# A change to a kernel

A Trainium2 kernel in raw Bass. Each change is traced through the code before it is run; then its result is given, and at the end why.

## The inputs

From the reference program:

~~~python
kernel_name = 'mk_gnn_resnorm_d2_gnn_r64_07ffb2'
~~~

The reference program's inputs, by name, type and shape:

~~~text
x: float32 [100000, 64]
src: int32 [50000]
dst: int32 [50000]
edge_attr_64: float32 [50000, 64]
edge_weight1: float32 [50000, 1]
node_vec1: float32 [100000, 1]
L0_gnn_Wq: float32 [64, 64]
L0_gnn_bq: float32 [64]
L0_gnn_W_src: float32 [64, 64]
L0_gnn_b_src: float32 [64]
L0_gnn_W_dst: float32 [64, 64]
L0_gnn_W_fc1: float32 [64, 64]
L0_gnn_b_fc1: float32 [64]
L0_gnn_W_fc2: float32 [64, 64]
L0_gnn_b_fc2: float32 [64]
L0_gnn_W_fc3: float32 [64, 64]
L0_gnn_b_fc3: float32 [64]
L0_gnn_W_kv: float32 [64, 128]
L0_gnn_b_kv: float32 [128]
L0_gnn_W_proj: float32 [64, 64]
L0_gnn_b_proj: float32 [64]
~~~

## The kernel

This version passes the check below. Parts that the changes do not touch are left out, as marked.

~~~python
import concourse.bass as bass
from concourse import mybir
from contextlib import ExitStack
F32, F16, I32 = mybir.dt.float32, mybir.dt.float16, mybir.dt.int32
ALU = mybir.AluOpType
ACT = mybir.ActivationFunctionType
AX = mybir.AxisListType.X
P = 128
C = 64
HEADS, HD = 4, 16
GROUP = 4
GE = GROUP * P
LO = 256
# ... lines 14 to 21 left out
class Pool2:
# ... lines 23 to 29 left out
    def sem(self, name):
        self.counters.append(self.nc.alloc_semaphore(f"{self.tag}_{name}"))
        return self.counters[-1]
    def sems(self, name, n=2):
        return [self.sem(f"{name}{k}") for k in range(n)]
    def passed(self, engine):
        if engine not in self.marks:
            self.marks[engine] = self.sem(f"passed_{engine}")
# ... lines 38 to 43 left out
class Steps:
    def __init__(self, eng, sem, base=0):
        self.eng, self.sem, self.base, self.n = eng, sem, base, 0
    def did(self, ins):
        ins.then_inc(self.sem, 1)
        self.n += 1
    def settle(self):
        self.eng.wait_ge(self.sem, self.base + self.n)
    def link(self, ins):
        self.did(ins)
        self.settle()
def need(eng, sem, value):
    if not (isinstance(value, int) and value == 0):
        eng.wait_ge(sem, value)
def repeat(eng, n, body):
    body(0)
    if n > 1:
        with eng.Fori(1, n) as i:
            body(i)
def setup(nc, k, d, io):
    T, HP, S = d["T"], d["HP"], d["S"]
# ... lines 65 to 87 left out
    after = t.sb("after", [P, 1])
# ... lines 89 to 91 left out
    loaded, wl, made, v_step, shifted, keyed, counted, summed = (
        t.sem(n) for n in ("loaded", "weights", "made", "v_step", "shifted", "keyed", "counted", "summed"))
    n_weights = 1 + 4 + 4 + 6 + 1 + 8 + 1 + 2 * GROUP
    with nc.Block() as block:
        @block.sync
        def _(sp):
# ... lines 98 to 100 left out
            sp.wait_ge(made, 1)
# ... lines 102 to 122 left out
        def _(g):
            nc.gpsimd.memset(k.w_kvx[:, :, :], 0.0)
            nc.gpsimd.memset(k.w_fc[:, :, :], 0.0)
            nc.gpsimd.memset(k.w_out[:, :, :], 0.0).then_inc(made, 1)
            nc.gpsimd.memset(k.ident[:, :], 0.0)
            nc.gpsimd.memset(k.ones[:, :], 1.0)
            nc.gpsimd.memset(tri[:, :], 1.0).then_inc(made, 1)
# ... lines 130 to 137 left out
            nc.gpsimd.memset(k.earlier[:, :], 1.0).then_inc(made, 1)
            g.wait_ge(made, 3)
            nc.gpsimd.affine_select(out=k.ident[:, :], in_=k.ident[:, :], compare_op=ALU.not_equal, fill=1.0,
                                    base=0, pattern=[[-1, P]], channel_multiplier=1)
            nc.gpsimd.affine_select(out=k.below[:, :], in_=tri[:, :], compare_op=ALU.is_gt, fill=0.0,
                                    base=0, pattern=[[1, P]], channel_multiplier=-1)
            last = k.earlier[:, GE - P:GE]
            nc.gpsimd.affine_select(out=last, in_=last, compare_op=ALU.is_gt, fill=0.0,
                                    base=0, pattern=[[-1, P]], channel_multiplier=1).then_inc(made, 1)
        @block.tensor
        def _(pe):
            pe.wait_ge(counted, 1)
            pe.wait_ge(made, 3)
            nc.tensor.matmul(ps[0:1, 0:4], k.ones[:, 0:1], drops[:, :], start=True, stop=True).then_inc(summed, 1)
        @block.vector
        def _(v):
            st = Steps(v, v_step)
# ... lines 155 to 161 left out
            st.did(nc.vector.tensor_tensor(drop[:, 1:T], key[:, 0:T - 1], key[:, 1:T], ALU.is_gt))
# ... lines 163 to 174 left out
class Digits:
    def __init__(self, nc, m, d, key):
        self.hi, self.lo = m.sb(f"hi_{key}", [P, d["T"]]), m.sb(f"lo_{key}", [P, d["T"]])
# ... lines 178 to 181 left out
def digits(nc, k, m, d, io, key):
    T, S = d["T"], d["S"]
# ... lines 184 to 191 left out
    loaded, step, stored = t.sem("loaded"), t.sem("step"), t.sem("stored")
    with nc.Block() as block:
        @block.sync
        def _(sp):
            sp.dma_start(ki[:, :], io[f"{key}_pt"]).then_inc(loaded, 16)
            sp.dma_start(ti[:, :], io[f"{key}_tp"]).then_inc(loaded, 16)
            sp.wait_ge(step, 2)
            sp.dma_start(g.hi_rows, hi16[:, :]).then_inc(stored, 16)
            sp.dma_start(g.key_rows, kf[:, :]).then_inc(stored, 16)
            sp.wait_ge(stored, 32)
        @block.vector
        def _(v):
            st = Steps(v, step)
# ... lines 205 to 210 left out
            nc.vector.tensor_copy(g.hi[:, :], dig[:, 0, :])
            nc.vector.tensor_copy(g.lo[:, :], dig[:, 1, :])
    t.close()
def one_hots(nc, k, g, at, lo_out, hi_out):
    nc.vector.tensor_scalar(lo_out, k.iota_lo[:, :], g.lo[:, bass.ds(at, 1)], None, ALU.is_equal)
    return nc.vector.tensor_scalar(hi_out, k.iota_hi[:, :, :], g.hi[:, bass.ds(at, 1)], None, ALU.is_equal)
class Counting:
    H = 14
    def __init__(self, nc, k, t, d, key):
# ... lines 220 to 223 left out
        self.hot, self.used = t.sem("count_hot"), t.sem("count_used")
    def vector(self, v, i, lo, hi):
        for j in range(lo, hi):
            if not isinstance(i, int) or i > 0:
# ... lines 228 to 230 left out
    def tensor(self, pe, i, lo, hi):
        for j in range(lo, hi):
            pe.wait_ge(self.hot, i * self.H + j + 1)
            for q in range(BLK):
                ins = self.nc.tensor.matmul(self.table[:, q * LO:(q + 1) * LO], self.hi1[:, j, q, :],
                                            self.lo1[:, j, :], start=False, stop=False, skip_group_check=True)
            ins.then_inc(self.used, 1)
def first_places(nc, k, t, d, key, counts, store_last):
    HP = d["HP"]
# ... lines 240 to 245 left out
    totals, based, step, last_ready, out_s = (t.sem(n) for n in ("totals", "based", "step", "last_ready", "out"))
    with nc.Block() as block:
        @block.vector
        def _(v):
            st = Steps(v, step)
# ... lines 251 to 254 left out
            st.did(nc.vector.tensor_tensor(start[:, :], run[:, :], count[:, :], ALU.subtract))
# ... lines 256 to 278 left out
class Messages:
    def __init__(self, nc, k, t, d, io):
# ... lines 281 to 293 left out
        self.s = {n: t.sems(n) for n in ("idx_in", "gathered", "x_used", "xT", "xT_sb", "tp", "out_ps", "out_used",
                                         "step", "pay_ready", "stored", "x_stored")}
        self.e = {n: t.sem(n) for n in ("ea_in", "h1_ps", "h1_sb", "h2_ps", "h2_sb", "w_ps", "w_sb", "kv_ps")}
        self.init = t.sem("init")
# ... lines 298 to 301 left out
    def attributes(self, sp, i):
        need(sp, self.e["h1_ps"], i)
        sp.sem_inc(self.t.passed("sp"), 1)
        sp.dma_start(self.ea[:, :], self.io["ea"][bass.ds(i, 1), :, :].rearrange("a p e -> p (a e)"))\
            .then_inc(self.e["ea_in"], 16)
    def sync(self, sp, i, next):
        for b in range(2):
            at = i * 2 * GROUP + b * GROUP
            need(sp, self.s["gathered"][b], i * 2 * GROUP * 16)
            sp.sem_inc(self.t.passed("sp"), 1)
            for side, key in enumerate(("src", "dst") if b == 0 else ("dst", "src")):
                sp.dma_start(self.idx[b][:, side, :], self.io[f"{key}_pt"][:, bass.ds(at, GROUP)])\
                    .then_inc(self.s["idx_in"][b], 16)
        if next:
            self.attributes(sp, i + 1)
    def gpsimd(self, g, i):
        for b in range(2):
            g.wait_ge(self.s["idx_in"][b], i * 32 + 32)
            need(g, self.s["x_used"][b], i)
            need(g, self.s["xT"][b], i)
# ... lines 322 to 328 left out
    def fc1(self, pe, i):
        pe.wait_ge(self.e["ea_in"], i * 16 + 16)
        need(pe, self.e["w_sb"], i)
# ... lines 332 to 341 left out
    def turn(self, pe, b, i):
        pe.wait_ge(self.s["gathered"][b], i * 128 + 128)
        if b == 0:
            need(pe, self.s["tp"][1], i)
        for q in range(GROUP):
            ins = self.nc.tensor.transpose(self.ps_x[b][:, q * P:(q + 1) * P], self.xg[b][:, q, :],
                                           self.k.ident[:, :])
        ins.then_inc(self.s["xT"][b], 1)
    def kv(self, pe, i):
        for b in range(2):
            pe.wait_ge(self.s["xT_sb"][b], i + 1)
            ins = self.nc.tensor.matmul(self.ps_x[0][:, :], self.k.w_kvx[:, b, :], self.xt[b][:, :], start=(b == 0),
                                        stop=(b == 1))
        ins.then_inc(self.e["kv_ps"], 1)
    def outputs(self, pe, b, i):
        pe.wait_ge(self.s["tp"][b], i + 1)
        if b == 0:
            need(pe, self.s["out_used"][1], i)
        else:
            pe.wait_ge(self.s["out_used"][0], i + 1)
        for q in range(GROUP):
            ins = self.nc.tensor.matmul(self.out_tile(q, 0, 3 * C), self.xt[b][:, q * P:(q + 1) * P],
                                        self.k.w_out[:, b, :], start=True, stop=True)
        ins.then_inc(self.s["out_ps"][b], 1)
    def tensor(self, pe, i, next, fill):
        self.turn(pe, 0, i)
        fill(0)
        self.turn(pe, 1, i)
        if next:
            self.fc1(pe, i + 1)
        self.kv(pe, i)
        fill(1)
        if next:
            self.fc2(pe, i + 1)
        self.outputs(pe, 0, i)
        if next:
            self.fc3(pe, i + 1)
        fill(2)
        self.outputs(pe, 1, i)
    def out_tile(self, q, lo, hi):
        return self.ps_o[:, q // 2, (q % 2) * 3 * C + lo:(q % 2) * 3 * C + hi]
    def store(self, act, i):
        for b in range(2):
            at = i * 2 * GROUP + b * GROUP
            act.wait_ge(self.s["pay_ready"][b], i + 1)
            act.sem_inc(self.t.passed("act"), 1)
            act.dma_start(self.k.d_pay_rows[:, bass.ds(at, GROUP), 0:XD], self.pay[b][:, :, C:])\
                .then_inc(self.s["stored"][b], 16)
    def store_x(self, act, b, i):
        act.wait_ge(self.s["x_used"][b], i + 1)
        act.sem_inc(self.t.passed("act"), 1)
        act.dma_start(self.k.d_pay_rows[:, bass.ds(i * 2 * GROUP + b * GROUP, GROUP), XD:], self.xd[b][:, :, :])\
            .then_inc(self.s["x_stored"][b], 16)
    def silu(self, act, n, out, i):
        act.wait_ge(self.e[f"h{n}_ps"], i + 1)
        self.nc.scalar.activation(out[:, :], self.ps_e[:, :], ACT.Silu, bias=self.k.b_col[:, n - 1:n])\
            .then_inc(self.e[f"h{n}_sb"], 1)
    def filters(self, act, i):
        act.wait_ge(self.e["w_ps"], i + 1)
# ... lines 401 to 418 stand in the diff
            self.attributes(sp, 0)
        if pe:
            self.fc1(pe, 0)
            self.fc2(pe, 0)
            self.fc3(pe, 0)
        if act:
            self.silu(act, 1, self.h1, 0)
            self.silu(act, 2, self.h2, 0)
            self.filters(act, 0)
    def take(self, v, b, i):
        v.wait_ge(self.s["gathered"][b], i * 128 + 128)
        need(v, self.s["x_stored"][b], i * 16)
# ... lines 431 to 439 left out
    def payload(self, v, b, i):
        nc, k, s = self.nc, self.k, self.s
        st = Steps(v, s["step"][b], i)
        pay, qb = self.pay[b], self.qb[b]
        need(v, s["stored"][b], i * 16)
# ... lines 445 to 458 left out
                                qb[:, :, :].rearrange("p g (h c) -> p g h c", h=HEADS), AX, ALU.add)\
            .then_inc(s["pay_ready"][b], 1)
class FirstNodes:
    def __init__(self, nc, k, t, d, io, J):
        self.nc, self.k, self.t, self.J, self.R = nc, k, t, J, d["R"]
        self.x = t.sb("nodes_x", [P, J, C])
        self.cen = t.sb("nodes_cen", [P, J, C])
        self.sq = t.sb("nodes_sq", [P, J, C])
        self.res = t.sb("nodes_res", [P, J, XW])
        self.stat = t.sb("nodes_stat", [P, 4, J])
        self.eps = t.sb("nodes_eps", [P, 1])
        self.last = t.sb("nodes_last", [P, d["R"]])
# ... lines 471 to 506 stand in the diff
        nc.vector.tensor_scalar(self.res[:, 0:rows, C], self.last[:, bass.ds(at, rows)], 1.0, None, ALU.mult)
        st.settle()
        nc.vector.tensor_tensor(self.res[:, 0:rows, 0:C], self.cen[:, 0:rows, :],
                                self.stat[:, 3, 0:rows].unsqueeze(2).to_broadcast([P, rows, C]), ALU.mult)\
            .then_inc(self.made, 1)
    def store(self, act, n, at, rows):
        act.wait_ge(self.made, n + 1)
        act.sem_inc(self.t.passed("act"), 1)
        act.dma_start(self.rows_out[:, bass.ds(at, rows), :], self.res[:, 0:rows, :]).then_inc(self.stored, 16)
def edges_and_nodes(nc, k, d, io):
    T, R = d["T"], d["R"]
    t = Pool2(nc, "msg")
# ... lines 519 to 526 stand in the diff
    ZR = R // A
    zeros = c.sb("zeros", [P, max(ZR, R - A * ZR), C])
    acc_rows = k.d_acc[0:d["N_PAD"], :].rearrange("(p r) c -> p r c", r=R)
    with nc.Block() as block:
        @block.sync
        def _(sp):
            m.begin(sp=sp)
            sp.wait_ge(zeroed, 2)
            def body(i):
                m.sync(sp, i, True)
                sp.dma_start(acc_rows[:, bass.ds(i * ZR, ZR), :], zeros[:, 0:ZR, :]).then_inc(zero_s, 16)
            repeat(sp, A, body)
            if R > A * ZR:
                sp.dma_start(acc_rows[:, A * ZR:R, :], zeros[:, 0:R - A * ZR, :]).then_inc(zero_s, 16)
            for rows in (k.d_acc[d["N_PAD"]:d["SPARE"], :], *(z[d["E_PAD"]:d["E_PAD"] + P, :] for z in k.d_z)):
                sp.dma_start(rows, zeros[:, 0, :]).then_inc(zero_s, 16)
            sp.wait_ge(zero_s, 16 * (A + (R > A * ZR) + 1 + len(k.d_z)))
        @block.gpsimd
        def _(g):
            repeat(g, A, lambda i: m.gpsimd(g, i))
        @block.tensor
        def _(pe):
# ... lines 549 to 551 left out
            repeat(pe, A, lambda i: m.tensor(pe, i, True, lambda n: counting.tensor(pe, i, cuts[n], cuts[n + 1])))
        @block.scalar
        def _(act):
            m.begin(act=act)
            repeat(act, A, lambda i: m.scalar(act, i, True))
        @block.vector
        def _(v):
# ... lines 559 to 563 left out
            def body(i):
                for b in range(2):
                    m.take(v, b, i)
                    counting.vector(v, i, b * Counting.H // 2, (b + 1) * Counting.H // 2)
                m.multiply(v, i)
                for b in range(2):
                    m.payload(v, b, i)
            repeat(v, A, body)
    first_places(nc, k, c, d, "src", counting.table, True)
    c.close()
    f = Pool2(nc, "nodes")
    nodes = FirstNodes(nc, k, f, d, io, J)
    init = f.sem("init")
    with nc.Block() as block:
        @block.sync
# ... lines 579 to 591 stand in the diff
                m.gpsimd(g, i)
        @block.tensor
        def _(pe):
            with pe.Fori(A, m.N - 1) as i:
                m.tensor(pe, i, True, lambda n: None)
            m.tensor(pe, m.N - 1, False, lambda n: None)
# ... lines 598 to 616 stand in the diff
        @block.vector
# ... lines 618 to 637 stand in the diff
    def __init__(self, nc, k, t, d, key, payload, width, dt, out):
        two = range(2)
        HP = d["HP"]
        self.nc, self.k, self.t, self.g, self.key = nc, k, t, k.digits[key], k.key[key]
        self.N, self.HP, self.payload, self.out = d["S"] // 2, HP, payload, out
        self.hi_b = [t.sb(f"hi_b{b}", [HP, GE], F16) for b in two]
        self.key_b = [t.sb(f"key_b{b}", [P, GE]) for b in two]
        self.pay = [t.sb(f"pay{b}", [P, GROUP, width], dt) for b in two]
        self.hi_t = [t.sb(f"hi_t{b}", [HP, BLK, GE], F16) for b in two]
        self.lo1 = [t.sb(f"lo1{b}", [P, GROUP, LO], F16) for b in two]
        self.hi1 = [t.sb(f"hi1{b}", [P, GROUP, BLK, HP], F16) for b in two]
        self.next = t.sb("next", [HP, KEYS_PER_PART], I32)
        self.low = [t.sb(f"low{b}", [HP, KEYS_PER_PART], F16) for b in two]
# ... lines 651 to 661 left out
        self.zeroed, self.started, self.whole = t.sem("zeroed"), t.sem("started"), t.sem("next_made")
    def sync(self, sp, i):
        s, g = self.s, self.g
        for b in range(2):
            at = i * 2 + b
            need(sp, s["prepared"][b], i)
            sp.sem_inc(self.t.passed("sp"), 1)
            sp.dma_start(self.hi_b[b][:, :], g.hi_rows[bass.ds(at, 1), :].to_broadcast([self.HP, GE]))\
                .then_inc(s["rows_in"][b], 16)
            sp.dma_start(self.key_b[b][:, :], g.key_rows[bass.ds(at, 1), :].to_broadcast([P, GE]))\
                .then_inc(s["rows_in"][b], 16)
            need(sp, s["scattered"][b], i * GROUP * 16)
            sp.sem_inc(self.t.passed("sp"), 1)
            sp.dma_start(self.pay[b][:, :, :], self.payload[:, bass.ds(i * 2 * GROUP + b * GROUP, GROUP), :])\
                .then_inc(s["pay_in"][b], 16)
    def scalar(self, act, b, n):
        s, nc = self.s, self.nc
        if b == 0:
            need(act, s["updated"][1], n)
            act.wait_ge(self.started, 1)
        else:
            act.wait_ge(s["updated"][0], n + 1)
        need(act, s["looked"][b], n)
        need(act, s["split"][1 - b], n + b)
        nc.scalar.activation(self.next[:, :], self.table[:, :], ACT.Copy).then_inc(self.whole, 1)
        act.wait_ge(self.whole, n * 2 + (b + 1))
        by = self.next[:, :].bitcast(mybir.dt.uint8).rearrange("p (c b) -> p c b", b=4)
        nc.scalar.activation(self.low[b][:, :], by[:, :, 0], ACT.Copy)
        nc.scalar.activation(self.high[b][:, :], by[:, :, 1], ACT.Copy, scale=256.0).then_inc(s["split"][b], 1)
    def begin(self, pe):
        pe.wait_ge(self.zeroed, 1)
        for half in (self.g.start_hi, self.g.start_lo):
            for q in range(0, KEYS_PER_PART, 512):
                ins = self.nc.tensor.matmul(self.table[:, q:q + 512], self.ident16[0:self.HP, 0:self.HP],
                                            half[:, q:q + 512], start=False, stop=False, skip_group_check=True)
        ins.then_inc(self.started, 1)
    def update(self, pe, b, n):
# ... lines 699 to 701 left out
        for g in range(GROUP):
            for q in range(BLK):
                ins = nc.tensor.matmul(self.table[:, q * LO:(q + 1) * LO], self.hi1[b][:, g, q, :],
                                       self.lo1[b][:, g, :], start=False, stop=False, skip_group_check=True)
        ins.then_inc(s["updated"][b], 1)
    def lookup(self, pe, b, n):
        s, nc = self.s, self.nc
        need(pe, s["reduced"][b], n)
        for g in range(GROUP):
            m = 0
            for part in (self.low[b], self.high[b]):
                for q in range(BLK):
                    ins = nc.tensor.matmul(self.look[b][:, g, :], self.hi_t[b][:, q, g * P:(g + 1) * P],
                                           part[:, q * LO:(q + 1) * LO], start=(m == 0), stop=(m == 2 * BLK - 1))
                    m += 1
        ins.then_inc(s["looked"][b], 1)
# ... lines 718 to 720 left out
    def prepare(self, v, b, n):
        s, nc = self.s, self.nc
        v.wait_ge(s["rows_in"][b], n * 32 + 32)
        need(v, s["looked"][b], n)
        need(v, s["pos_ready"][b], n)
# ... lines 726 to 731 left out
        need(v, s["prepared"][1 - b], n + b)
        for g in range(GROUP):
            at = n * 2 * GROUP + (b * GROUP + g)
            w = (g + 1) * P
            ins = nc.vector.scalar_tensor_tensor(self.same[:, g, 0:w], self.key_b[b][:, 0:w],
                                                 self.key[:, bass.ds(at, 1)], self.k.earlier[:, GE - w:],
                                                 ALU.is_equal, ALU.mult, accum_out=self.rank[b][:, g:g + 1])
        ins.then_inc(s["prepared"][b], 1)
    def reduce(self, v, b, n):
        s, nc = self.s, self.nc
        v.wait_ge(s["looked"][b], n + 1)
        need(v, s["reduced"][1 - b], n + b)
        for g in range(GROUP):
            ins = nc.vector.tensor_tensor_reduce(out=self.hit[:, g, :], in0=self.lo1[b][:, g, :],
                                                 in1=self.look[b][:, g, :], scale=1.0, scalar=0.0, op0=ALU.mult,
                                                 op1=ALU.add, accum_out=self.base[b][:, g:g + 1])
        ins.then_inc(s["reduced"][b], 1)
        v.wait_ge(s["reduced"][b], n + 1)
        need(v, s["scattered"][b], n * GROUP * 16)
# ... lines 751 to 764 left out
def sort_payload(nc, k, d, io):
    m = Pool2(nc, "dst")
    entered = m.sem("entered")
# ... lines 768 to 787 left out
    zeroed, copied = c.sem("zeroed"), c.sem("copied")
    steps = d["T"] // Counting.H
    with nc.Block() as block:
# ... lines 791 to 795 left out
        def _(v):
            nc.vector.memset(counting.table[:, :], 0.0).then_inc(zeroed, 1)
            repeat(v, steps, lambda i: counting.vector(v, i, 0, Counting.H))
        @block.tensor
        def _(pe):
            pe.wait_ge(zeroed, 1)
            repeat(pe, steps, lambda i: counting.tensor(pe, i, 0, Counting.H))
# ... lines 803 to 806 left out
    with nc.Block() as block:
        @block.sync
        def _(sp):
            repeat(sp, p.N, lambda i: p.sync(sp, i))
        @block.scalar
        def _(act):
            def body(i):
                for b in range(2):
                    p.scalar(act, b, i)
            repeat(act, p.N, body)
        @block.tensor
        def _(pe):
            p.begin(pe)
            def body(i):
                for b in range(2):
                    p.update(pe, b, i)
                    p.lookup(pe, b, i)
            repeat(pe, p.N, body)
        @block.vector
        def _(v):
            p.zero()
            def body(i):
                p.prepare(v, 0, i)
                if not isinstance(i, int) or i > 0:
                    p.reduce(v, 1, i - 1)
                p.prepare(v, 1, i)
                p.reduce(v, 0, i)
            repeat(v, p.N, body)
            p.reduce(v, 1, p.N - 1)
        @block.gpsimd
        def _(g):
            def body(i):
                for b in range(2):
                    p.gpsimd(g, b, i)
            repeat(g, p.N, body)
# ... lines 842 to 844 left out
def final_nodes(nc, k, d, io):
    R, J = d["R"], d["J"]
    SLOTS = 4
    N = R // J // SLOTS
    t = Pool2(nc, "final")
    slots = range(SLOTS)
    xin = [t.sb(f"x{b}", [P, J, XW]) for b in slots]
    acc = [t.sb(f"acc{b}", [P, J, C]) for b in slots]
    cen = [t.sb(f"cen{b}", [P, J, C]) for b in slots]
    sq = [t.sb(f"sq{b}", [P, J, C]) for b in slots]
    stat = [t.sb(f"stat{b}", [P, 4, J]) for b in slots]
    eps = t.sb("eps", [P, 1])
    s = {n: t.sems(n, SLOTS) for n in ("in", "step", "sum", "centred", "squared", "dev", "scale", "res", "stored")}
    init = t.sem("init")
    xt_nodes = k.d_xt.rearrange("(a b) o -> a (b o)", b=XW)[0:d["N_PAD"], :].rearrange("(p r) c -> p r c", r=R)
    acc_nodes = k.d_acc[0:d["N_PAD"], :].rearrange("(p r) c -> p r c", r=R)
    out_nodes = io["out"].rearrange("(p r) c -> p r c", r=R)
    with nc.Block() as block:
        @block.sync
        def _(sp):
            def body(n):
                for b in slots:
                    at = n * SLOTS * J + b * J
                    need(sp, s["centred"][b], n)
                    sp.sem_inc(t.passed("sp"), 1)
                    sp.dma_start(xin[b][:, :, :], xt_nodes[:, bass.ds(at, J), :]).then_inc(s["in"][b], 16)
                    sp.dma_start(acc[b][:, :, :], acc_nodes[:, bass.ds(at, J), :]).then_inc(s["in"][b], 16)
            repeat(sp, N, body)
        @block.gpsimd
        def _(g):
            def body(n):
                for b in slots:
                    at = n * SLOTS * J + b * J
                    g.wait_ge(s["res"][b], n + 1)
                    g.sem_inc(t.passed("pool"), 1)
                    g.dma_start(out_nodes[:, bass.ds(at, J), :], cen[b][:, :, :]).then_inc(s["stored"][b], 16)
            repeat(g, N, body)
            for b in slots:
                g.wait_ge(s["stored"][b], 16 * N)
        @block.scalar
        def _(act):
            act.wait_ge(init, 1)
            def body(n):
                for b in slots:
                    act.wait_ge(s["centred"][b], n + 1)
                    for j in range(J):
                        ins = nc.scalar.activation(sq[b][:, j, :], cen[b][:, j, :], ACT.Square,
                                                   accum_out=stat[b][:, 1, j:j + 1])
                    ins.then_inc(s["squared"][b], 1)
                    act.wait_ge(s["squared"][b], n + 1)
                    nc.scalar.activation(stat[b][:, 2, :], stat[b][:, 1, :], ACT.Sqrt, bias=eps[:, 0:1],
                                         scale=1.25 ** 2 / C).then_inc(s["dev"][b], 1)
            repeat(act, N, body)
        @block.vector
        def _(v):
            nc.vector.memset(eps[:, :], EPS).then_inc(init, 1)
            def centre(b, n):
                st = Steps(v, s["step"][b], n * 2)
                v.wait_ge(s["in"][b], n * 32 + 32)
                nc.vector.scalar_tensor_tensor(acc[b][:, :, :], acc[b][:, :, :], 0.2, xin[b][:, :, 0:C], ALU.mult,
                                               ALU.add).then_inc(s["sum"][b], 1)
                v.wait_ge(s["sum"][b], n + 1)
                st.link(nc.vector.tensor_reduce(stat[b][:, 0, :], acc[b][:, :, :], AX, ALU.add))
                st.link(nc.vector.tensor_scalar(stat[b][:, 0, :], stat[b][:, 0, :], 1.0 / C, None, ALU.mult))
                need(v, s["stored"][b], n * 16)
                nc.vector.tensor_tensor(cen[b][:, :, :], acc[b][:, :, :],
                                        stat[b][:, 0, :].unsqueeze(2).to_broadcast([P, J, C]), ALU.subtract)\
                    .then_inc(s["centred"][b], 1)
            def finish(b, n):
                v.wait_ge(s["dev"][b], n + 1)
                nc.vector.reciprocal(stat[b][:, 3, :], stat[b][:, 2, :]).then_inc(s["scale"][b], 1)
                v.wait_ge(s["scale"][b], n + 1)
                nc.vector.scalar_tensor_tensor(cen[b][:, :, :], cen[b][:, :, :], 1.25,
                                               stat[b][:, 3, :].unsqueeze(2).to_broadcast([P, J, C]), ALU.mult,
                                               ALU.mult)\
                    .then_inc(s["res"][b], 1)
            def body(n):
                for b in slots:
                    centre(b, n)
                    if b > 0:
                        finish(b - 1, n)
                    elif not isinstance(n, int) or n > 0:
                        finish(SLOTS - 1, n - 1)
            repeat(v, N, body)
            finish(SLOTS - 1, N - 1)
    t.close()
def segments(nc, k, d, g, tag):
    T = d["T"]
    t = Pool2(nc, f"seg_{tag}")
    before, after = t.sb("before", [P, 1]), t.sb("after", [P, 1])
# ... lines 935 to 937 left out
    v_step, shifted, ready = t.sem("v_step"), t.sem("shifted"), t.sem("ready")
    with nc.Block() as block:
# ... lines 940 to 946 left out
        def _(v):
            st = Steps(v, v_step)
# ... lines 949 to 951 left out
            st.did(nc.vector.tensor_tensor(g.cont[:, 1:T], g.key[:, 1:T], g.key[:, 0:T - 1], ALU.is_equal))
            st.did(nc.vector.tensor_tensor(g.last[:, 0:T - 1], g.key[:, 0:T - 1], g.key[:, 1:T], ALU.not_equal))
            st.link(nc.vector.tensor_scalar(g.lead[:, :], g.key[:, :], g.key[:, 0:1], None, ALU.is_equal))
            st.link(nc.vector.tensor_reduce(n_lead[:, :], g.lead[:, :], AX, ALU.add))
            st.did(nc.vector.tensor_scalar(g.whole[:, :], n_lead[:, :], float(T), None, ALU.is_equal))
            nc.vector.memset(g.end_lead[:, T - 1:T], 1.0)
            st.did(nc.vector.tensor_copy(g.end_lead[:, 0:T - 1], g.last[:, 0:T - 1]))
            st.link(nc.vector.scalar_tensor_tensor(rowf[:, :], n_lead[:, :], -1.0, k.place[:, 0:1], ALU.add, ALU.add))
            nc.vector.tensor_copy(g.row[:, :], rowf[:, :])
            st.did(nc.vector.tensor_tensor(g.end_lead[:, :], g.end_lead[:, :], g.lead[:, :], ALU.mult))
            v.wait_ge(shifted, 32)
            st.did(nc.vector.tensor_tensor(g.joins[:, :], g.key[:, 0:1], before[:, :], ALU.is_equal))
# ... lines 964 to 974 left out
def hand_over(nc, k, tag, width, state, carry, op, weight):
# ... lines 976 to 979 left out
    turned, wt_in, scanned, back = t.sem("turned"), t.sem("wt_in"), t.sem("scanned"), t.sem("back")
# ... lines 981 to 998 left out
def attention(nc, k, d, io):
    T, S = d["T"], d["S"]
# ... lines 1001 to 1008 left out
    loaded, keyed = a.sem("loaded"), a.sem("keyed")
# ... lines 1010 to 1026 left out
    step = a.sem("step")
    with nc.Block() as block:
        @block.vector
        def _(v):
            st = Steps(v, step)
            st.link(nc.vector.tensor_scalar(pen[:, :], g.cont[:, :], -1.0, BIG, ALU.add, ALU.mult))
            for h in range(HEADS):
                st.did(nc.vector.tensor_tensor_scan(top[:, h, :], pen[:, :], V[:, :, C + h], -BIG, ALU.add, ALU.max))
# ... lines 1035 to 1043 left out
    step, for_exp, exped = a.sem("step"), a.sem("for_exp"), a.sem("exped")
# ... lines 1045 to 1101 left out
class NodeRows:
    def __init__(self, nc, k, t, d, V, at65):
# ... lines 1104 to 1110 left out
        self.cen = t.sb("cen", [P, W, C])
        self.sq = t.sb("sq", [P, W, C])
        self.stat = t.sb("stat", [P, 4, W])
# ... lines 1114 to 1119 left out
        (self.xd_in, self.y_made, self.summed, self.mean, self.centred, self.squared, self.dev, self.scale,
         self.made, self.scattered) = (t.sem(f"rows_{n}") for n in ("xd_in", "y_made", "summed", "mean", "centred",
                                                                    "squared", "dev", "scale", "made", "scattered"))
    def sync(self, sp, n):
        need(sp, self.y_made, n)
        sp.sem_inc(self.t.passed("sp"), 1)
        sp.dma_start(self.xd[:, :, :], self.k.d_pay_rows[:, bass.ds(n * self.W, self.W), XD:])\
            .then_inc(self.xd_in, 16)
# ... lines 1128 to 1135 left out
    def turn(self, pe, b, n):
# ... lines 1137 to 1142 left out
        for q in range(GROUP):
            ins = self.nc.tensor.transpose(self.ps_t[:, q * P:(q + 1) * P], self.att[b][:, q, :], self.k.ident[:, :])
        ins.then_inc(self.s["turned"][b], 1)
# ... lines 1146 to 1149 left out
    def project(self, pe, b, n):
# ... lines 1151 to 1153 left out
        for q in range(GROUP):
            ins = self.nc.tensor.matmul(self.ps_y[:, b * GROUP + q, :], self.att_t[b][:, q * P:(q + 1) * P],
                                        self.k.w_proj[:, :], start=True, stop=True)
        ins.then_inc(self.s["proj"][b], 1)
    def centre(self, v, n):
        nc, mean = self.nc, self.stat[:, 0, :]
# ... lines 1160 to 1165 left out
        nc.vector.tensor_reduce(mean, self.y[:, :, :], AX, ALU.add).then_inc(self.summed, 1)
        v.wait_ge(self.summed, n + 1)
        nc.vector.tensor_scalar(mean, mean, 1.0 / C, None, ALU.mult).then_inc(self.mean, 1)
        v.wait_ge(self.mean, n + 1)
        need(v, self.made, n)
        nc.vector.tensor_tensor(self.cen[:, :, :], self.y[:, :, :],
                                mean.unsqueeze(2).to_broadcast([P, self.W, C]), ALU.subtract)\
            .then_inc(self.centred, 1)
    def square(self, act, n):
        nc = self.nc
        act.wait_ge(self.centred, n + 1)
        need(act, self.made, n)
        for j in range(self.W):
            ins = nc.scalar.activation(self.sq[:, j, :], self.cen[:, j, :], ACT.Square,
                                       accum_out=self.stat[:, 1, j:j + 1])
        ins.then_inc(self.squared, 1)
        act.wait_ge(self.squared, n + 1)
        nc.scalar.activation(self.stat[:, 2, :], self.stat[:, 1, :], ACT.Sqrt, bias=self.eps[:, 0:1], scale=1.0 / C)\
            .then_inc(self.dev, 1)
    def finish(self, v, n):
        nc = self.nc
        v.wait_ge(self.dev, n + 1)
        nc.vector.reciprocal(self.stat[:, 3, :], self.stat[:, 2, :]).then_inc(self.scale, 1)
        need(v, self.scattered, n * self.W * 16)
        nc.vector.tensor_scalar(self.idx[:, :], self.at65[:, bass.ds(n * self.W, self.W)], 1.0, None, ALU.mult)
        v.wait_ge(self.scale, n + 1)
        nc.vector.tensor_tensor(self.res[:, :, :], self.cen[:, :, :],
                                self.stat[:, 3, :].unsqueeze(2).to_broadcast([P, self.W, C]), ALU.mult)\
            .then_inc(self.made, 1)
    def gpsimd(self, g, n):
        g.wait_ge(self.made, n + 1)
# ... lines 1197 to 1201 left out
def rows_and_places(nc, k, d, io, V, g, carry, factor):
    a = Pool2(nc, "rows")
    rows = NodeRows(nc, k, a, d, V, g.at)
    places = Placing(nc, k, a, d, "src", io["rec"], 2, I32, k.d_rec_sorted)
    N = rows.N
    step, cols = a.sem("step"), a.sem("cols")
    FW = 4
    with nc.Block() as block:
        @block.sync
        def _(sp):
            def body(i):
                places.sync(sp, i)
                rows.sync(sp, i)
# ... lines 1215 to 1218 left out
            def body(i):
                for b in range(2):
                    places.update(pe, b, i)
                    rows.turn(pe, b, i)
                    places.lookup(pe, b, i)
                    rows.project(pe, b, i)
# ... lines 1225 to 1227 left out
            def body(i):
                places.scalar(act, 0, i)
                rows.copy(act, 0, i)
                places.scalar(act, 1, i)
                if not isinstance(i, int) or i > 0:
                    rows.square(act, i - 1)
                rows.copy(act, 1, i)
# ... lines 1235 to 1237 left out
        def _(v):
# ... lines 1239 to 1242 left out
            with v.Fori(0, (C + HEADS) // FW) as f:
                for q in range(FW):
                    col = V[:, :, bass.ds(f * FW + q, 1)].rearrange("p t o -> p (t o)")
                    ins = nc.vector.scalar_tensor_tensor(col, g.end_lead[:, :], carry[:, bass.ds(f * FW + q, 1)],
                                                         col, ALU.mult, ALU.add)
                ins.then_inc(cols, 1)
# ... lines 1249 to 1255 left out
            def body(i):
                later, more = not isinstance(i, int) or i > 0, not isinstance(i, int) or i < N - 1
                places.prepare(v, 0, i)
                if later:
                    places.reduce(v, 1, i - 1)
                    rows.centre(v, i - 1)
                places.prepare(v, 1, i)
                if more:
                    rows.weigh(v, 0, i + 1)
                places.reduce(v, 0, i)
                if later:
                    rows.finish(v, i - 1)
                if more:
                    rows.weigh(v, 1, i + 1)
# ... lines 1270 to 1276 left out
            def body(i):
                places.gpsimd(gp, 0, i)
                if not isinstance(i, int) or i > 0:
                    rows.gpsimd(gp, i - 1)
                places.gpsimd(gp, 1, i)
# ... lines 1282 to 1291 left out
        self.rows = [t.sb(f"rows{b}", [P, self.W, width]) for b in range(2)]
# ... lines 1293 to 1296 left out
        def body(n):
            for b in range(2):
                g.wait_ge(self.s["idx_made"][b], n + 1)
                need(g, self.s["copied"][b], n)
                g.sem_inc(self.t.passed("pool"), 1)
                for q in range(self.W):
                    g.indirect_dma_start(out=self.rows[b][:, q, :], out_offset=None, in_=table,
                                         in_offset=bass.IndirectOffsetOnAxis(ap=self.idx[b][:, q:q + 1], axis=0))\
                        .then_inc(self.s["gathered"][b], 16)
# ... lines 1306 to 1326 left out
        def body(n):
            ready(n)
            for b in range(2):
                act.wait_ge(s["copied"][b], self.N)
                need(act, s["scattered"][b], n * self.W * 16)
                act.sem_inc(self.t.passed("act"), 1)
                self.nc.scalar.activation(self.idx[b][:, :], at[:, bass.ds(self.tile(b, n), self.W)], ACT.Copy)
                self.nc.scalar.activation(self.rows[b][:, :, :], self.G[:, bass.ds(self.tile(b, n), self.W), 0:C],
                                          ACT.Copy).then_inc(s["staged"][b], 1)
        repeat(act, self.N, body)
    def scatter(self, g, table):
        def body(n):
            for b in range(2):
                g.wait_ge(self.s["staged"][b], n + 1)
                g.sem_inc(self.t.passed("pool"), 1)
                for q in range(self.W):
                    g.indirect_dma_start(out=table, in_=self.rows[b][:, q, :], in_offset=None,
                                         out_offset=bass.IndirectOffsetOnAxis(ap=self.idx[b][:, q:q + 1], axis=0))\
                        .then_inc(self.s["scattered"][b], 16)
# ... lines 1346 to 1348 left out
def layers(nc, k, d, io):
    T = d["T"]
    m = Pool2(nc, "lay")
    TC = 4 * Gathering.W
    CH = T // TC
    FW = 8
# ... lines 1355 to 1367 left out
    loaded, keyed = a.sem("loaded"), a.sem("keyed")
# ... lines 1369 to 1380 left out
    step = a.sem("step")
# ... lines 1382 to 1397 left out
    step, turned = a.sem("step"), a.sem("turned")
# ... lines 1399 to 1424 left out
    for layer in range(3):
# ... lines 1426 to 1437 left out
        begun, scanned, held, scaled, paired, added, stored = (
            a.sem(n) for n in ("begun", "scanned", "held", "scaled", "paired", "added", "stored"))
        zin_in = a.sems("zin_in")
        ended, turned, passed_on, back, weighed, got, fixed, done = (
            a.sem(n) for n in ("ended", "turned", "passed_on", "back", "weighed", "got", "fixed", "done"))
        with nc.Block() as block:
            @block.gpsimd
            def _(gp):
# ... lines 1446 to 1448 left out
                else:
                    gp.wait_ge(stored, 16 * CH)
# ... lines 1451 to 1464 left out
            def _(v):
# ... lines 1466 to 1468 left out
                def chunk(c, u, i):
                    lo = c * TC
# ... lines 1471 to 1474 left out
                    with v.Fori(0, C // FW) as f:
                        for q in range(FW):
                            col = G[:, bass.ds(lo, TC), bass.ds(f * FW + q, 1)].rearrange("p t o -> p (t o)")
                            ins = nc.vector.tensor_tensor_scan(col, g.cont[:, bass.ds(lo, TC)], col,
                                                               ends[:, bass.ds(f * FW + q, 1)], ALU.mult, ALU.add)
                        ins.then_inc(scanned, 1)
# ... lines 1481 to 1494 left out
                def body(i):
                    for u in range(2):
                        chunk(i * 2 + u, u, i)
# ... lines 1498 to 1516 left out
            def _(sp):
                if summing:
                    def body(i):
                        for u in range(2):
                            c = i * 2 + u
                            if not isinstance(i, int):
                                sp.wait_ge(added, c * 2 - 2)
                            elif c >= 2:
                                sp.wait_ge(added, 2 * (c - 1))
                            sp.sem_inc(a.passed("sp"), 1)
                            for n in range(2):
                                sp.dma_start(zin[u][n][:, :, :], z_rows[n][:, bass.ds(c * TC, TC), :])\
                                    .then_inc(zin_in[u], 16)
                    repeat(sp, CH // 2, body)
                else:
                    with sp.Fori(0, CH) as c:
                        sp.wait_ge(scaled, c + 1)
                        sp.sem_inc(a.passed("sp"), 1)
                        sp.dma_start(z_rows[layer][:, bass.ds(c * TC, TC), :], G[:, bass.ds(c * TC, TC), 0:C])\
                            .then_inc(stored, 16)
        a.close()
    m.close()
def build(nc, d, io):
    k = Pool2(nc, "k")
    N_PAD, E_PAD, T = d["N_PAD"], d["E_PAD"], d["T"]
# ... lines 1542 to 1594 left out
def kernel(**inputs):
# ... lines 1596 to 1601 left out
    io = {n: nc.dram_tensor(f"in_{n}", a.shape, _mybir.dt.from_np(a.dtype), kind="ExternalInput").ap()
          for n, a in arrays.items()}
    io["out"] = nc.dram_tensor("out_rows", (d["N_PAD"], C), F32, kind="ExternalOutput").ap()
# ... lines 1605 to 1607 left out
~~~

## The check

Each version is built for the chip and then run in the instruction-level simulator with its race detector on. The run must end, and the outputs must be finite and agree with the reference within bounds. A version can fail by a data race, a semaphore race, a deadlock, NaN or inf, wrong values, a read of memory that it has not written, or a refusal by the build. The simulator fills memory that was never written with NaN and refuses most reads of bytes that still belong to an earlier tile.

## Change 1, to the kernel above

~~~diff
--- before.py
+++ after.py
@@ -401,18 +401,23 @@
         need(act, self.s["tp"][1], i)
         self.nc.scalar.activation(self.w3[:, :], self.ps_e[:, :], ACT.Identity, bias=self.k.b_col[:, 2:3])\
             .then_inc(self.e["w_sb"], 1)
-    def scalar(self, act, i, next):
+    def scalar(self, act, i, next, fill=None):
         for b in range(2):
             act.wait_ge(self.s["xT"][b], i + 1)
             need(act, self.s["out_ps"][b], i)
             self.nc.scalar.activation(self.xt[b][:, :], self.ps_x[b][:, :], ACT.Copy).then_inc(self.s["xT_sb"][b], 1)
             self.store_x(act, b, i)
+            if fill and b == 0:
+                fill(0)
         if next:
             self.silu(act, 1, self.h1, i + 1)
         if not isinstance(i, int) or i > 0:
             self.store(act, i - 1)
         if next:
             self.silu(act, 2, self.h2, i + 1)
+        if fill:
+            fill(1)
+        if next:
             self.filters(act, i + 1)
     def begin(self, sp=None, pe=None, act=None):
         if sp:
@@ -471,36 +476,40 @@
         self.rows_in = io["x"].rearrange("(p r) c -> p r c", r=d["R"])
         self.rows_out = k.d_xt.rearrange("(a b) o -> a (b o)", b=XW)[0:d["N_PAD"], :]\
             .rearrange("(p r) c -> p r c", r=d["R"])
-        (self.last_in, self.x_in, self.step, self.centred, self.squared, self.dev, self.made,
-         self.stored) = (t.sem(f"nodes_{n}") for n in ("last_in", "x_in", "step", "centred", "squared", "dev",
+        (self.last_in, self.x_in, self.step, self.scale, self.centred, self.squared, self.dev, self.made,
+         self.stored) = (t.sem(f"nodes_{n}") for n in ("last_in", "x_in", "step", "scale", "centred", "squared", "dev",
                                                        "made", "stored"))
     def sync(self, sp, n, at, rows):
         need(sp, self.centred, n)
         sp.sem_inc(self.t.passed("sp"), 1)
         sp.dma_start(self.x[:, 0:rows, :], self.rows_in[:, bass.ds(at, rows), :]).then_inc(self.x_in, 16)
-    def centre(self, v, n, rows):
-        nc, st = self.nc, Steps(v, self.step, n * 4)
+    def mean(self, v, n, rows):
+        nc, st = self.nc, Steps(v, self.step, n * 3)
         x, mean = self.x[:, 0:rows, :], self.stat[:, 0, 0:rows]
         v.wait_ge(self.x_in, n * 16 + 16)
         st.link(nc.vector.tensor_tensor(x, x, self.k.b_proj[:, 0:1, :].to_broadcast([P, rows, C]), ALU.add))
         st.link(nc.vector.tensor_reduce(mean, x, AX, ALU.add))
-        st.link(nc.vector.tensor_scalar(mean, mean, 1.0 / C, None, ALU.mult))
+        st.did(nc.vector.tensor_scalar(mean, mean, 1.0 / C, None, ALU.mult))
+    def centre(self, v, n, rows):
+        nc, x, mean = self.nc, self.x[:, 0:rows, :], self.stat[:, 0, 0:rows]
+        v.wait_ge(self.step, n * 3 + 3)
         need(v, self.made, n)
         nc.vector.tensor_tensor(self.cen[:, 0:rows, :], x, mean.unsqueeze(2).to_broadcast([P, rows, C]),
                                 ALU.subtract).then_inc(self.centred, 1)
-    def scalar(self, act, n, rows):
+    def squares(self, act, n, lo, hi):
+        if lo == 0:
+            act.wait_ge(self.centred, n + 1)
+        for j in range(lo, hi):
+            ins = self.nc.scalar.activation(self.sq[:, j, :], self.cen[:, j, :], ACT.Square,
+                                            accum_out=self.stat[:, 1, j:j + 1])
+        ins.then_inc(self.squared, 1)
+    def deviation(self, act, n, rows):
         nc = self.nc
-        act.wait_ge(self.centred, n + 1)
-        need(act, self.made, n)
-        for j in range(rows):
-            ins = nc.scalar.activation(self.sq[:, j, :], self.cen[:, j, :], ACT.Square,
-                                       accum_out=self.stat[:, 1, j:j + 1])
-        ins.then_inc(self.squared, 1)
-        act.wait_ge(self.squared, n + 1)
+        act.wait_ge(self.squared, n * 2 + 2)
         nc.scalar.activation(self.stat[:, 2, 0:rows], self.stat[:, 1, 0:rows], ACT.Sqrt, bias=self.eps[:, 0:1],
                              scale=1.0 / C).then_inc(self.dev, 1)
     def finish(self, v, n, at, rows):
-        nc, st = self.nc, Steps(v, self.step, n * 4 + 3)
+        nc, st = self.nc, Steps(v, self.scale, n)
         v.wait_ge(self.dev, n + 1)
         need(v, self.stored, n * 16)
         st.did(nc.vector.reciprocal(self.stat[:, 3, 0:rows], self.stat[:, 2, 0:rows]))
@@ -519,8 +528,8 @@
     m = Messages(nc, k, t, d, io)
     A = T // Counting.H
     B = m.N - A
-    J = R // B
-    rest = R - J * B
+    J = -(-R // B)
+    J_last = R - (B - 1) * J
     c = Pool2(nc, "count")
     counting = Counting(nc, k, c, d, "src")
     zeroed, zero_s = c.sem("zeroed"), c.sem("zero")
@@ -579,13 +588,11 @@
         def _(sp):
             sp.dma_start(nodes.last[:, :], k.d_last.rearrange("a b -> (a b)").rearrange("(p r) -> p r", r=R))\
                 .then_inc(nodes.last_in, 16)
-            def body(n, next=True):
+            def body(n, rows=J, next=True):
                 m.sync(sp, n + A, next)
-                nodes.sync(sp, n, n * J, J)
+                nodes.sync(sp, n, n * J, rows)
             repeat(sp, B - 1, body)
-            body(B - 1, False)
-            if rest:
-                nodes.sync(sp, B, B * J, rest)
+            body(B - 1, J_last, False)
         @block.gpsimd
         def _(g):
             with g.Fori(A, m.N) as i:
@@ -598,19 +605,25 @@
         @block.scalar
         def _(act):
             act.wait_ge(init, 1)
+            def nodes_before(n, part):
+                if not isinstance(n, int) or n > 0:
+                    if part == 0:
+                        nodes.squares(act, n - 1, 0, J // 2)
+                    else:
+                        nodes.squares(act, n - 1, J // 2, J)
+                        nodes.deviation(act, n - 1, J)
             def body(n, next=True):
-                m.scalar(act, n + A, next)
+                m.scalar(act, n + A, next, lambda part: nodes_before(n, part))
                 if not isinstance(n, int) or n > 0:
                     nodes.store(act, n - 1, (n - 1) * J, J)
-                nodes.scalar(act, n, J)
             repeat(act, B - 1, body)
             body(B - 1, False)
-            nodes.store(act, B - 1, (B - 1) * J, J)
             m.store(act, m.N - 1)
-            if rest:
-                nodes.scalar(act, B, rest)
-                nodes.store(act, B, B * J, rest)
-            act.wait_ge(nodes.stored, 16 * (B + (rest > 0)))
+            nodes.squares(act, B - 1, 0, J_last // 2)
+            nodes.squares(act, B - 1, J_last // 2, J_last)
+            nodes.deviation(act, B - 1, J_last)
+            nodes.store(act, B - 1, (B - 1) * J, J_last)
+            act.wait_ge(nodes.stored, 16 * B)
             for b in range(2):
                 act.wait_ge(m.s["stored"][b], 16 * m.N)
                 act.wait_ge(m.s["x_stored"][b], 16 * m.N)
@@ -618,20 +631,19 @@
         def _(v):
             nc.vector.memset(nodes.eps[:, :], EPS).then_inc(init, 1)
             v.wait_ge(nodes.last_in, 16)
-            def body(n):
+            def body(n, rows=J):
                 m.take(v, 0, n + A)
-                if not isinstance(n, int) or n > 0:
-                    nodes.finish(v, n - 1, (n - 1) * J, J)
-                nodes.centre(v, n, J)
+                nodes.mean(v, n, rows)
                 m.take(v, 1, n + A)
                 m.multiply(v, n + A)
                 for b in range(2):
                     m.payload(v, b, n + A)
-            repeat(v, B, body)
-            nodes.finish(v, B - 1, (B - 1) * J, J)
-            if rest:
-                nodes.centre(v, B, rest)
-                nodes.finish(v, B, B * J, rest)
+                if not isinstance(n, int) or n > 0:
+                    nodes.finish(v, n - 1, (n - 1) * J, J)
+                nodes.centre(v, n, rows)
+            repeat(v, B - 1, body)
+            body(B - 1, J_last)
+            nodes.finish(v, B - 1, (B - 1) * J, J_last)
     f.close()
     t.close()
 class Placing:
~~~

### Trace

**Step 1. Hunks in order.**
- `Messages.scalar`: new `fill=None`. `fill(0)` runs after the b = 0 copy and `store_x`, `fill(1)` after `silu(2)`. The second `if next:` is split before `filters`.
- `FirstNodes.__init__`: one more semaphore, `nodes_scale`.
- `centre` becomes `mean` (semaphore `step`, three per trip) plus `centre`. Touches `x`, `stat[:,0]`, `cen`.
- `scalar` becomes `squares(lo, hi)` and `deviation`. `squared` now gets two increments per trip and the wait on `made` is gone. Touches `cen`, `sq`, `stat[:,1]`, `stat[:,2]`.
- `finish`: its `Steps` uses `scale` with base n.
- `edges_and_nodes`: `J` is the ceiling of R/B, `J_last` the remainder for the last trip; the `rest` trip is gone.
- SP, ACT and Vector bodies are rearranged: node n is squared and finished in trip n+1.

**Step 2. Counts of `step` and `scale`.** Trip 0: `mean` has base 0, links to 1 and 2, then `did` raises to 3. `centre` waits `n * 3 + 3` = 3. Trip 5: base 15, waits 16 and 17, then 18; `centre` waits 18. Only `mean` increments `step`, and each trip's wait drains it before the next begins. `finish(k)` does one `did` with base k and settles at k+1: values 1, 2, ..., B. No unmatched count remains.

**Step 3. Count of `squared`.** Each node calls `squares` twice, one increment each. `deviation(k)` waits 2k+2: node 0 waits 2, node 5 waits 12, node B-1 waits 2B. All increments come from the ACT queue, whose engine queue is strict FIFO as the Trainium skill's PSUM page states, and the wait reaches the total issued so far. No different set of increments can meet it.

**Step 4. Is the removed `need(act, self.made, n)` covered?** It guarded `stat[:,2]` against the previous trip's `finish`, and `stat[:,1]` against the `Sqrt` whose `dev` that `finish` waits for. In trip n, `squares(n-1, 0, ...)` waits `centred` >= n. That increment is on `centre(n-1)`, which waited `made` >= n-1. `made` n-1 comes from `finish(n-2)`, which had waited `dev` >= n-1 and had settled its reciprocal read of `stat[:,2]`. So the old readers of `stat[:,1]` and `stat[:,2]` are finished. For `sq`, `deviation(n-2)` followed the wait on `squared`. The removed wait is implied by `centred`. The second half starts no new hazard: it follows that same wait on ACT and writes other j.

**Step 5. Can `centre(n)` overwrite `cen` under a reader?** ACT's `squares(n-1)` reads `cen`; `finish(n-1)` waits `dev` >= n, whose instruction follows `act.wait_ge(self.squared, n * 2 + 2)`. Vector's own `finish(n-1)` reads `cen` in the instruction that raises `made`, and `need(v, self.made, n)` precedes the write. Trip 0 skips both legitimately. Covered on both engines.

**Step 6. `x` and the mean, now live longer.** `mean(n)` runs before `finish(n-1)` and `centre(n)`. `x` for n is loaded after `need(sp, self.centred, n)`, so `centre(n-1)` has read the old `x` and old `stat[:,0]`; `mean(n)` waits `x_in` 16n+16. `finish(n-1)` touches planes 2 and 3 only, and ACT planes 1 and 2, so plane 0 survives until `centre(n)`. Its third operation is not settled in `mean`, but `v.wait_ge(self.step, n * 3 + 3)` comes before the read, which meets the same-engine read-after-write warning of the Trainium skill's VectorE page.

**Step 7. Does `res` hold?** `finish(k)` needs `stored` >= 16k. The store of k-1 is issued in ACT trip k, and `finish(k)` runs in Vector trip k+1. The write of column C comes ahead of the `made` instruction, and also ahead of `settle`, on the strict FIFO queue. ACT stores after `made` >= k+1, so each load and store count matches.

**Step 8. Deadlock: ACT against Vector.** ACT trip n at `fill(0)` needs `centred` n, at the end of Vector trip n-1. That trip needs payload n-1+A, hence the payload store n-2+A, which is issued inside ACT trip n-1 before `fill(1)`. It also needs `dev` n-1, from `fill(1)` of ACT trip n-1. ACT trip n-1 ends with `nodes.store(n-2)`, waiting `made` n-1 from `finish(n-2)`, which comes after the payloads of that same Vector trip. Those payloads need PE's outputs, whose ACT inputs (`xT_sb`, `silu`) all precede that wait. Trip n needs only earlier or same-trip work; no cycle.

**Step 9. Deadlock: SP and PE.** SP trip n loads indices n+A, attributes n+A+1, then waits `centred` n. PE in trip n needs attributes n+A+1, issued before this wait. Reaching SP trip n needs `centred` n-1, from Vector trip n-2. `fc2` waits for `silu(1)`, `fc3` for `silu(2)`, and `filters` still waits for `w_ps` after both, with `fill(1)` waiting only on ACT's own `squared`. The printed waits close; waits inside `multiply` are left out.

**Step 10. Last trip.** SP `body(B - 1, J_last, False)` loads `J_last` rows; Vector `body(B - 1, J_last)` matches. ACT trip B-1 squares node B-2 with J rows and stores it, then stores the last payload, which Vector produces before `centre(B-1)`. ACT then waits `centred` B, computes, and waits `made` B. Vector's last `finish` gives that. B stores give `16 * B`.

**Step 11. Is `J_last` usable?** `squares(0, J_last // 2)` has no `ins` if `J_last` is below 2, and a negative `J_last` would also break. If m.N is T/8 (its line is left out) and T is a multiple of 56, T = 56k gives A = 4k and B = 3k. `ZR = R // A` must be positive for the zeroing loop, so R >= 4k and J >= 2; J // 2 is at least 1. For k = 9, R = 400: J = 15, `J_last` = 10. For R = 80: J = 3, `J_last` = 2. For R = 79 it would be 1. R and T are left out, so this stays a risk without a printed fault.

**Step 12. Space and operands.** When R does not divide by B, J grows by one: 3 × 256 + 260 + 16 = 1044 bytes per partition. No instruction has a new operand kind; slices `0:rows` stay within J because `J_last` <= J. One more semaphore is used; the total cannot be formed.

**Step 13. Weighing.** No data or semaphore race and no cycle was found. The riskiest new access is the ACT square pass over `stat[:,1]` and `cen` without `made`, closed by `act.wait_ge(self.centred, n + 1)` together with `need(v, self.made, n)` in `centre`. The remaining doubt is the unseen value of `J_last`, which would show as a build failure. The forecast is a pass.

Verdict before the run: it passes the check (chance of passing: 83 in 100).

### Result

The version passed the check.

## Why change 1 passed

A near version deadlocked:

~~~text
DeadlockException: Deadlock detected!
simulate(): machine quiescent with 10 timeline(s) still parked — deadlock:
  Core 0: DVE waits for an instruction of its own.
  The program has branches, so an instruction said to be still to come may never run.
  Core 0: DVE is stuck at I-1739 (TensorReduce, kernel.py:491): nodes_nodes_step (Sem135) is 4 and must be >= 5. DVE I-1733 (TensorTensor, kernel.py:490) adds 1 on each pass of its loop, and DVE is stuck in that loop at I-1739; 8 more instructions would add to it.
[cut]
~~~

From that version to this one:

~~~diff
--- before.py
+++ after.py
@@ -477,6 +477,6 @@
         self.rows_out = k.d_xt.rearrange("(a b) o -> a (b o)", b=XW)[0:d["N_PAD"], :]\
             .rearrange("(p r) c -> p r c", r=d["R"])
-        (self.last_in, self.x_in, self.step, self.centred, self.squared, self.dev, self.made,
-         self.stored) = (t.sem(f"nodes_{n}") for n in ("last_in", "x_in", "step", "centred", "squared", "dev",
+        (self.last_in, self.x_in, self.step, self.scale, self.centred, self.squared, self.dev, self.made,
+         self.stored) = (t.sem(f"nodes_{n}") for n in ("last_in", "x_in", "step", "scale", "centred", "squared", "dev",
                                                        "made", "stored"))
     def sync(self, sp, n, at, rows):
@@ -485,5 +485,5 @@
         sp.dma_start(self.x[:, 0:rows, :], self.rows_in[:, bass.ds(at, rows), :]).then_inc(self.x_in, 16)
     def mean(self, v, n, rows):
-        nc, st = self.nc, Steps(v, self.step, n * 4)
+        nc, st = self.nc, Steps(v, self.step, n * 3)
         x, mean = self.x[:, 0:rows, :], self.stat[:, 0, 0:rows]
         v.wait_ge(self.x_in, n * 16 + 16)
@@ -493,5 +493,5 @@
     def centre(self, v, n, rows):
         nc, x, mean = self.nc, self.x[:, 0:rows, :], self.stat[:, 0, 0:rows]
-        v.wait_ge(self.step, n * 4 + 3)
+        v.wait_ge(self.step, n * 3 + 3)
         need(v, self.made, n)
         nc.vector.tensor_tensor(self.cen[:, 0:rows, :], x, mean.unsqueeze(2).to_broadcast([P, rows, C]),
@@ -510,5 +510,5 @@
                              scale=1.0 / C).then_inc(self.dev, 1)
     def finish(self, v, n, at, rows):
-        nc, st = self.nc, Steps(v, self.step, n * 4 + 3)
+        nc, st = self.nc, Steps(v, self.scale, n)
         v.wait_ge(self.dev, n + 1)
         need(v, self.stored, n * 16)
~~~

The place most likely to break was the count on `step`. In the earlier kernel Vector ran `finish(n-1)` before `centre(n)`, so each earlier node had put four increments on `step` when `centre(n)` began, and the base `n * 4` was exact. The change moves `nodes.mean(v, n, rows)` ahead of `nodes.finish(v, n - 1, ...)`. The order is now three increments from `mean(0)`, then `mean(1)`, and only afterwards `finish(0)`.

The near version kept `Steps(v, self.step, n * 4)` in `mean` and `Steps(v, self.step, n * 4 + 3)` in `finish`. Trip 0 leaves `step` at 3. In trip 1 the `tensor_tensor` raises it to 4, and `link` waits for 4 + 1 = 5. The missing increment belongs to `finish(0)`, later on the same queue. The message says exactly this: the TensorReduce is stuck, `nodes_nodes_step` "is 4 and must be >= 5", and "DVE waits for an instruction of its own".

This version gives `finish` its own semaphore, `Steps(v, self.scale, n)`, and counts `mean` by `n * 3`. Trip 1 then waits for 4, 5 and 6, all raised by `mean(1)`. The rule comes from the code and the message: an in-order engine cannot pass a wait whose increment it issues later.

The trace in hindsight. Step 2 decided it: "Trip 5: base 15, waits 16 and 17, then 18", and `scale` runs 1 to B. 

Step 7 is thinnest: `settle` there counts only the reciprocal, so column C rests on queue order before the instruction that raises `made`. The simulator's race detector accepted that pair; a chip was not run.

Step 11 rests on left-out lines for R, T and `m.N`. The pass settles that `J_last` is usable for the tested shape, and that the left-out waits in step 9 close no cycle there. Other shapes were not run.

To carry over. When a software-pipelining change reorders two helpers that share one counting semaphore on an in-order engine, recount every base and wait in the new issue order, and check that no wait needs an increment issued later on that queue.
